# A change to a kernel

A Trainium2 kernel in Tile. Each change is traced through the code before it is run; then its result is given, and at the end why.

## The inputs

From the reference program:

~~~python
kernel_name = 'mk_sandwich_d1_jaxref_r4_3aec03'
~~~

The reference program's inputs, by name, type and shape:

~~~text
L0_attn_x: float32 [8, 512, 512]
L0_attn_W_DKV: float32 [512, 128]
L0_attn_b_DKV: float32 [128]
L0_attn_W_DQ: float32 [512, 128]
L0_attn_b_DQ: float32 [128]
L0_attn_W_UK: float32 [128, 512]
L0_attn_b_UK: float32 [512]
L0_attn_W_UV: float32 [128, 512]
L0_attn_b_UV: float32 [512]
L0_attn_W_UQ: float32 [128, 512]
L0_attn_b_UQ: float32 [512]
L0_attn_W_KR: float32 [512, 32]
L0_attn_b_KR: float32 [32]
L0_attn_W_QR: float32 [512, 32]
L0_attn_b_QR: float32 [32]
L0_attn_W_O: float32 [512, 512]
L0_attn_b_O: float32 [512]
L0_ffn_router_weight: float32 [16, 512]
L0_ffn_e_bias: float32 [16]
L0_ffn_w_up: float32 [16, 512, 256]
L0_ffn_w_down: float32 [16, 256, 512]
L0_ffn_shared_up: float32 [512, 1024]
L0_ffn_shared_down: float32 [1024, 512]
~~~

## The kernel

This version passes the check below. Parts that the changes do not touch are left out, as marked.

~~~python
import itertools
import math
from contextlib import ExitStack
import numpy as np
import concourse.bass as bass
import concourse.tile as tile
from concourse import mybir
from concourse.masks import make_identity
from concourse._compat import with_exitstack
F32 = mybir.dt.float32
AF = mybir.ActivationFunctionType
ALU = mybir.AluOpType
AX = mybir.AxisListType
PSUM = bass.MemoryType.PSUM
P = 128
EPS = 1e-5
NUM_HEADS = 16
HEAD_DIM = 32
N_GROUP = 4
TOPK_GROUP = 2
TOP_K = 2
def rope_table(seq_len, dim):
    pos = np.arange(seq_len, dtype=np.float32)[:, None]
    div = np.exp(np.arange(0, dim, 2, dtype=np.float32) * np.float32(-math.log(10000.0) / dim))
    angle = (pos * div.astype(np.float32)).astype(np.float64)
    pe = np.zeros((seq_len, dim), dtype=np.float32)
    pe[:, 0::2] = np.sin(angle)
    pe[:, 1::2] = np.cos(angle)
    return np.ascontiguousarray(pe.T)
# ... lines 30 to 58 left out
):
    nc = tc.nc
    B, S, D = x.shape
    NE, _, INTER = w_up.shape
    HID = shared_up.shape[1]
    NT = S // P
    NK = D // P
    NI = INTER // P
    NH = HID // P
    NGRP = NUM_HEADS // 4
    SCALE = 1.0 / math.sqrt(HEAD_DIM)
    GSZ = NE // N_GROUP
    HALF = S // 2
    T = B * S
    I32, U32 = mybir.dt.int32, mybir.dt.uint32
    const = ctx.enter_context(tc.tile_pool(name="const", bufs=1))
    small = ctx.enter_context(tc.tile_pool(name="small", bufs=4))
    sh = ctx.enter_context(tc.tile_pool(name="sh", bufs=1))
    ps_o = ctx.enter_context(tc.tile_pool(name="ps_o", bufs=8, space=PSUM))
    dram = ctx.enter_context(tc.tile_pool(name="dram", bufs=1, space=bass.MemoryType.DRAM))
    sb = ctx.enter_context(tc.tile_pool(name="sb", bufs=1))
    until_routed = ExitStack()
    at = until_routed.enter_context(tc.tile_pool(name="at", bufs=1))
    REGION = T + P
    NTILES = (TOP_K * T) // P + NE - 1
    W, NUMBER = D + 2 * NE, D + NE
    table = dram.tile([NE * REGION + P, W], F32, name="table")
    sums = [dram.tile([T + P, D], F32, name=f"sums_{i}") for i in range(2)]
    def load_rows(src, b, name):
        t = sh.tile([P, NT, D], F32, tag="x", name=f"{name}_{b}")
        for i in range(NT):
            nc.sync.dma_start(t[:, i, :], src[b, i * P : (i + 1) * P, :])
        return t
    xs, res = {0: load_rows(x, 0, "x")}, {}
    BLK = HEAD_DIM
    NB = P // BLK
    NV = 2
    NP = 4 - NV
    none = at.tile([P, NB, NV, NT, BLK], F32, tag="pB", name="none")
    none = none.rearrange("p j h c q -> p (j h c q)")[:, 0:W]
    nc.vector.memset(none, 0.0)
    nc.gpsimd.iota(none[:, NUMBER : NUMBER + 1], pattern=[[0, 1]], base=T, channel_multiplier=1,
                   allow_small_or_imprecise_dtypes=True)
    nc.sync.dma_start(table[NE * REGION :, :], none)
    none = table[NE * REGION :, :]
    ao = at.tile([P, NT, W], F32, name="ao")
    nc.gpsimd.memset(ao[:, :, NUMBER + 1 :], 0.0)
    numbers = sb.tile([P, B * NT], F32, name="numbers")
    nc.gpsimd.iota(numbers, pattern=[[P, B * NT]], base=0, channel_multiplier=1,
                   allow_small_or_imprecise_dtypes=True)
    experts_ = sb.tile([P, NE], F32, name="experts")
    nc.gpsimd.iota(experts_, pattern=[[1, NE]], base=0, channel_multiplier=0,
                   allow_small_or_imprecise_dtypes=True)
    ident = const.tile([P, P], F32, name="ident")
    make_identity(nc, ident)
    eps_t = const.tile([P, 1], F32, name="eps_t")
    nc.vector.memset(eps_t, EPS)
    nc.scalar.preload_act_table_set("natural_log_exp_and_others")
    def chunked(src, name, pool):
        t = pool.tile([P, src.shape[0] // P, src.shape[1]], F32, name=name)
        nc.sync.dma_start(t, src.rearrange("(c p) n -> p c n", p=P))
        return t
    def column(src, name):
        t = at.tile([P, 1], F32, name=name)
        nc.sync.dma_start(t, src.rearrange("(p o) -> p o", o=1))
        return t
    def on_all_partitions(src, name):
        n = src.shape[0]
        t = at.tile([P, n], F32, name=name)
        nc.sync.dma_start(t, src.partition_broadcast(P))
        return t
    def content_weights(w, b, name):
        wt = at.tile([P, D], F32, name=f"w_{name}")
        nc.sync.dma_start(wt, w)
        bt = at.tile([P, NGRP], F32, name=f"b_{name}")
        with nc.allow_non_contiguous_dma(reason="a bias of 2 KB, once"):
            nc.sync.dma_start(bt, b.rearrange("(m p) -> p m", p=P))
        return wt, bt
    def rope_weights(w, b, name):
        wt = at.tile([P, NK, HEAD_DIM], F32, name=f"w_{name}")
        nc.sync.dma_start(wt, w.rearrange("(c p) d -> p c d", p=P))
        bt = at.tile([P, 1], F32, name=f"b_{name}")
        for s in range(4):
            nc.sync.dma_start(
                bt[s * HEAD_DIM : (s + 1) * HEAD_DIM, :], b.rearrange("(p o) -> p o", o=1)
            )
        return wt, bt
    wdkv, bdkv = chunked(w_dkv, "wdkv", at), column(b_dkv, "bdkv")
    wdq, bdq = chunked(w_dq, "wdq", at), column(b_dq, "bdq")
    wkr, bkr = rope_weights(w_kr, b_kr, "kr")
    wqr, bqr = rope_weights(w_qr, b_qr, "qr")
    pe = at.tile([P, S], F32, name="pe")
    for s in range(4):
        nc.sync.dma_start(pe[s * HEAD_DIM : (s + 1) * HEAD_DIM, :], pe_t)
    wuk, buk = content_weights(w_uk, b_uk, "uk")
    wuq, buq = content_weights(w_uq, b_uq, "uq")
    for t in (wuq, buq, wqr, bqr):
        nc.vector.tensor_scalar(t, t, SCALE, None, ALU.mult)
    wuv = at.tile([P, D], F32, name="wuv")
    nc.sync.dma_start(wuv, w_uv)
    buv = at.tile([P, NK], F32, name="buv")
    with nc.allow_non_contiguous_dma(reason="a bias of 2 KB, once"):
        nc.sync.dma_start(buv, b_uv.rearrange("(m p) -> p m", p=P))
    wo = chunked(w_o, "wo", at)
    bo = on_all_partitions(b_o, "bo")
    wr = chunked(w_router_t, "wr", at)
    ebias = on_all_partitions(e_bias, "ebias")
    tri = const.tile([P, NE, NE], F32, name="tri")
    nc.vector.memset(tri, 0.0)
    for i in range(1, NE):
        nc.vector.memset(tri[:, i, 0:i], 1.0)
    wsd = const.tile([P, NH, D], F32, name="wsd")
    wsu = const.tile([P, NK, HID], F32, name="wsu")
    slots = [const.tile([P, NT, TOP_K], I32, name=f"slots_{b}") for b in range(B)]
    counts = [const.tile([P, NE], F32, name=f"counts_{i}") for i in range(B + 1)]
    ones = const.tile([P, P], F32, name="ones")
    nc.vector.memset(ones, 1.0)
    nc.vector.memset(counts[0], 0.0)
    earlier = const.tile([P, P], F32, name="earlier")
    nc.gpsimd.memset(earlier, 1.0)
    nc.gpsimd.affine_select(
        out=earlier, in_=earlier, pattern=[[1, P]], compare_op=ALU.is_gt, fill=0.0,
        base=0, channel_multiplier=-1,
    )
    eR = const.tile([P, NE], F32, name="eR")
    nc.gpsimd.iota(eR, pattern=[[REGION, NE]], base=P, channel_multiplier=0,
                   allow_small_or_imprecise_dtypes=True)
    def norm_stats(rows, name):
        n = len(rows)
        mv = small.tile([P, n, 2], F32, tag="mv", name=f"mv_{name}")
        for i, r in enumerate(rows):
            st = small.tile([P, 6], F32, tag="st", name=f"st_{name}_{i}")
            nc.vector.bn_stats(st, r)
            nc.vector.bn_aggr(mv[:, i, :], st)
        rstd = small.tile([P, n], F32, tag="rstd", name=f"rstd_{name}")
        nc.scalar.activation(rstd, mv[:, :, 1], AF.Ln, bias=eps_t)
        nc.scalar.activation(rstd, rstd, AF.Exp, scale=-0.5)
        t = small.tile([P, n], F32, tag="newton", name=f"newton_{name}")
        nc.vector.tensor_tensor(t, rstd, rstd, ALU.mult)
        nc.vector.scalar_tensor_tensor(t, mv[:, :, 1], EPS, t, ALU.add, ALU.mult)
        nc.vector.tensor_scalar(t, t, -0.5, 1.5, ALU.mult, ALU.add)
        nc.vector.tensor_tensor(rstd, rstd, t, ALU.mult)
        off = small.tile(list(rstd.shape), F32, tag="off", name=f"off_{name}")
        nc.vector.scalar_tensor_tensor(off, mv[:, :, 0], -1.0, rstd, ALU.mult, ALU.mult)
        return rstd, off
    def normalize(dst, src, rstd, off, i):
        nc.scalar.activation(
            dst, src, AF.Identity, bias=off[:, i : i + 1], scale=rstd[:, i : i + 1]
        )
    def turn_rows(rows, dstT, i, name):
        pt = ps_o.tile([P, NK, P], F32, tag="o", name=f"pt_{name}_{i}")
        for k in range(NK):
            nc.tensor.transpose(pt[:, k, :], rows[:, i, k * P : (k + 1) * P], ident)
        nc.scalar.copy(dstT[:, :, i * P : (i + 1) * P], pt)
    xnT, lat, vs, kq = {}, {}, {}, {}
    def norm_x(b):
        rstd, off = norm_stats([xs[b][:, i, :] for i in range(NT)], f"a{b}")
        for i in range(NT):
            normalize(xs[b][:, i, :], xs[b][:, i, :], rstd, off, i)
    def turn_x(b, i):
        if i == 0:
            xnT[b] = sh.tile([P, NK, S], F32, tag="xnT", name=f"xnT_{b}")
        turn_rows(xs[b], xnT[b], i, f"a{b}")
        if i == NT - 1:
            del xs[b]
    def project(b, what):
        w, bias = {"ckv": (wdkv, bdkv), "cq": (wdq, bdq)}[what]
        ps = ps_o.tile([P, S], F32, tag="o", name=f"ps_{what}_{b}")
        for k in range(NK):
            nc.tensor.matmul(
                ps, lhsT=w[:, k, :], rhs=xnT[b][:, k, :], start=(k == 0), stop=(k == NK - 1)
            )
        t = at.tile([P, S], F32, tag=what, name=f"{what}_{b}")
        nc.scalar.activation(t, ps, AF.Identity, bias=bias)
        lat[b, what] = t
    def project_rope(b):
        ps = ps_o.tile([P, S], F32, tag="o", name=f"ps_rope_{b}")
        for k in range(NK):
            for s, w in enumerate((wkr, wkr, wqr, wqr)):
                nc.tensor.matmul(
                    ps[s * HEAD_DIM : (s + 1) * HEAD_DIM, :],
                    lhsT=w[:, k, :],
                    rhs=xnT[b][:, k, :],
                    start=(k == 0),
                    stop=(k == NK - 1),
                )
        half = P // 2
        for i, (what, bias) in enumerate((("kr", bkr), ("qr", bqr))):
            r = slice(i * half, (i + 1) * half)
            t = at.tile([P, S], F32, tag=what, name=f"{what}_{b}")[0:half, :]
            nc.vector.scalar_tensor_tensor(t, ps[r, :], bias[r, :], pe[r, :], ALU.add, ALU.mult)
            lat[b, what] = t
    def rope_scores(b, a):
        tiles = []
        for qt in (2 * a, 2 * a + 1):
            ps = ps_o.tile([P, S], F32, tag="o", name=f"ps_rope_{b}_{qt}")
            r0 = qt % 2 * HEAD_DIM
            nc.tensor.matmul(
                ps,
                lhsT=lat[b, "qr"][r0 : r0 + HEAD_DIM, qt * P : (qt + 1) * P],
                rhs=lat[b, "kr"][r0 : r0 + HEAD_DIM, :],
                start=True,
                stop=True,
            )
            tiles.append(ps)
        for qt, ps in zip((2 * a, 2 * a + 1), tiles):
            rope[b, qt] = at.tile([P, S], F32, tag="rope", name=f"rope_{b}_{qt}", bufs=NT)
            nc.scalar.copy(rope[b, qt], ps)
    def values(b, i):
        if i == 0:
            vs[b] = at.tile([P, NT, D], F32, tag="v", name=f"v_{b}")
        ps = ps_o.tile([P, D], F32, tag="o", name=f"ps_v_{b}_{i}")
        nc.tensor.matmul(
            ps, lhsT=lat[b, "ckv"][:, i * P : (i + 1) * P], rhs=wuv, start=True, stop=True
        )
        nc.scalar.copy(vs[b][:, i, :], ps)
    def heads(b, m):
        got = []
        for w, bias, c, tag in (
            (wuk, buk, lat[b, "ckv"], "k"),
            (wuq, buq, lat[b, "cq"], "q"),
        ):
            ps = ps_o.tile([P, S], F32, tag="o", name=f"ps_{tag}_{b}_{m}")
            nc.tensor.matmul(ps, lhsT=w[:, m * P : (m + 1) * P], rhs=c, start=True, stop=True)
            t = at.tile([P, S], F32, tag=tag, name=f"{tag}_{b}_{m}", bufs=2)
            nc.scalar.activation(t, ps, AF.Identity, bias=bias[:, m : m + 1])
            got.append(t)
        kq[b, m] = got
    NSTEP = NGRP * NT
    rope, probs, pTs, ctxs, dens, wides = {}, {}, {}, {}, {}, {}
    last_max, last_turn = {}, []
    turned = [
        dram.tile([P, NB, NV * NT * BLK], F32, name=f"turned_{i}") for i in range(NT)
    ]
    def scores(b, g):
        m, qt = divmod(g, NT)
        k, q = kq[b, m]
        tiles, order = {}, [*range(NP, 4), *range(NP)]
        for h in order:
            tiles[h] = ps_o.tile([P, S], F32, tag="o", name=f"s_{b}_{g}_{h}")
            r0 = h * HEAD_DIM
            nc.tensor.matmul(
                tiles[h],
                lhsT=q[r0 : r0 + HEAD_DIM, qt * P : (qt + 1) * P],
                rhs=k[r0 : r0 + HEAD_DIM, :],
                start=True,
                stop=True,
            )
        pb = at.tile([P, NV, S], F32, tag="pb", name=f"pb_{b}_{g}")
        pr = [pb[:, h, :] for h in range(NV)]
        if NP:
            p = at.tile([P, NP, S], F32, tag="p", name=f"p_{b}_{g}", bufs=2)
            pr = [p[:, h, :] for h in range(NP)] + pr
        nmax = small.tile([P, 4], F32, tag="nmax", name=f"nmax_{b}_{g}")
        if qt == 0:
            dens[b, m] = small.tile([P, NT, 4], F32, tag="den", name=f"den_{b}_{m}")
        for h in order:
            p_h = pr[h]
            last_max[b, g] = nc.vector.tensor_tensor_reduce(
                out=p_h,
                in0=tiles[h],
                in1=rope[b, qt],
                scale=-1.0,
                scalar=3.0e38,
# ... lines 323 to 328 left out
            nc.scalar.activation(
                p_h,
                p_h,
                AF.Exp,
                bias=nmax[:, h : h + 1],
                scale=-1.0,
                accum_out=dens[b, m][:, qt, h : h + 1],
            )
        probs[b, g] = pr, pb
    def in_order(ins, behind, reason):
        tc.add_manual_dep(
            ins.ins,
            behind.ins.name,
            mybir.DependencyInfo(mybir.DependencyClass.NoSync, mybir.DependencyReason.SCHED_ONLY),
            reason=reason,
        )
    def by_vector(b, m):
        return (b, m) != (B - 1, NGRP - 1)
    def turned_probs(b, m):
        if (b, m) not in pTs:
            pT = NP and at.tile([P, NP, NT, S], F32, tag="pT", name=f"pT_{b}_{m}")
            pTb = at.tile([P, NT * NB, NV, NT, BLK], F32, tag="pTb", name=f"pTb_{b}_{m}")
            pTs[b, m] = pT, pTb
        return pTs[b, m]
    def keys_first(b, g, hs):
        m, qt = divmod(g, NT)
        for h in hs:
            pr = probs[b, g][0][h]
            pt = ps_o.tile([P, NT, P], F32, tag="o", name=f"pt_{b}_{g}_{h}")
            for c in range(NT):
                nc.tensor.transpose(pt[:, c, :], pr[:, c * P : (c + 1) * P], ident)
            pT, pTb = turned_probs(b, m)
            if h < NP:
                to = pT[:, h, :, qt * P : (qt + 1) * P]
            else:
                to = pTb[:, qt * NB : (qt + 1) * NB, h - NP].rearrange("p i c q -> p c i q")
                pt = pt.rearrange("p c (i q) -> p c i q", q=BLK)
            if (NP - 1 - h) % 2 == 0:
                nc.scalar.copy(to, pt)
            else:
                nc.vector.tensor_copy(to, pt)
    def blocks(b, g):
        pb, last = probs[b, g][1], last_max.pop((b, g))
        pB = at.tile([P, NB, NV, NT, BLK], F32, tag="pB", name=f"pB_{b}_{g}")
        for h in range(0, NV, 2):
            hs = slice(h, min(h + 2, NV))
            turn = nc.vector.transpose(
                pB[:, :, hs].rearrange("p j h c q -> p (h c) j q"),
                pb[:, hs].rearrange("p h (c j q) -> p (h c) j q", j=NB, q=BLK),
            )
            in_order(turn, last, "the exponentials take a while")
        last_turn.append(turn)
        to = turned[g % NT].rearrange("(j k) i x -> i k j x", k=BLK)
        for i in range(NB):
            nc.sync.dma_start(
                to[i], pB[i * BLK : (i + 1) * BLK].rearrange("k j h c q -> k j (h c q)")
            )
    def put_together(b, g):
        m, qt = divmod(g, NT)
        to = turned_probs(b, m)[1][:, qt * NB : (qt + 1) * NB]
        return nc.sync.dma_start(to.rearrange("p i h c q -> p i (h c q)"), turned[qt])
    def denominators(b, m):
        rden = small.tile([P, NT, 4], F32, tag="rden", name=f"rden_{b}_{m}")
        nc.vector.reciprocal(rden, dens.pop((b, m)))
        wide = at.tile([P, NT, P], F32, tag="wide", name=f"wide_{b}_{m}")
        nc.gpsimd.tensor_copy(
            wide.rearrange("p t (h d) -> p t h d", h=4),
            rden.unsqueeze(3).to_broadcast([P, NT, 4, HEAD_DIM]),
        )
        wides[b, m] = wide
    def turn_denominators(b, m, pt=None):
        wide = wides.pop((b, m))
        if pt is None:
            pt = ps_o.tile([P, NT, P], F32, tag="o", name=f"pt_d_{b}_{m}")
        for i in range(NT):
            nc.tensor.transpose(pt[:, i, :], wide[:, i, :], ident)
        ctxs[b, m] = at.tile([P, S], F32, tag="ctx", name=f"ctx_{b}_{m}", bufs=NGRP)
        nc.scalar.copy(ctxs[b, m], pt.rearrange("p t q -> p (t q)"))
    def weighted_sum(b, m, ps=None):
        if ps is None:
            ps = ps_o.tile([P, S], F32, tag="o", name=f"o_{b}_{m}")
        pT, pTb = pTs.pop((b, m))
        for c in range(NT):
            for h in range(4):
                r0 = h * HEAD_DIM
                col = (4 * m + h) * HEAD_DIM
                to = ps[r0 : r0 + HEAD_DIM, :]
                nc.tensor.matmul(
                    to if h < NP else to.rearrange("p (n q) -> p n q", q=BLK),
                    lhsT=vs[b][:, c, col : col + HEAD_DIM],
                    rhs=pT[:, h, c, :] if h < NP else pTb[:, :, h - NP, c, :],
                    start=(c == 0),
                    stop=(c == NT - 1),
                )
        nc.vector.tensor_tensor(ctxs[b, m], ps, ctxs[b, m], ALU.mult)
    def bias_out():
        wide = at.tile([P, NK, P], F32, tag="wide", name="wide_b")
        ps = ps_o.tile([P, D], F32, tag="o", name="ps_bias")
        for k in range(NK):
            nc.gpsimd.tensor_copy(wide[:, k, :], buv[:, k : k + 1].to_broadcast([P, P]))
            nc.tensor.matmul(
                ps, lhsT=wide[:, k, :], rhs=wo[:, k, :], start=(k == 0), stop=(k == NK - 1)
            )
        nc.vector.tensor_tensor(bo, bo, ps, ALU.add)
    xT, sc_, chosen_ = {}, {}, {}
    def project_out(b, i):
        if i == 0:
            res[b] = load_rows(x, b, "res")
        ps = ps_o.tile([P, D], F32, tag="o", name=f"ps_ao_{b}_{i}")
        for c in range(NK):
            out_of_group(ps, b, c, i)
        nc.vector.tensor_tensor(ao[:, i, 0:D], ps, bo, ALU.add)
    def store_x(b, i, rows):
        stored[b, i] = nc.sync.dma_start(out[b, i * P : (i + 1) * P, :], rows)
    stored = {}
    def residual(b):
        rows = [ao[:, i, 0:D] for i in range(NT)]
        rstd, off = norm_stats(rows, f"o{b}")
        for i, r in enumerate(rows):
            normalize(r, r, rstd, off, i)
            xb = res[b][:, i, :]
            nc.vector.tensor_tensor(xb, xb, r, ALU.add)
            store_x(b, i, xb)
    def norm_f(b):
        rstd, off = norm_stats([res[b][:, i, :] for i in range(NT)], f"f{b}")
        for i in range(NT):
            normalize(ao[:, i, 0:D], res[b][:, i, :], rstd, off, i)
        del res[b]
    def turn_f(b, i):
        if i == 0:
            xT[b] = sh.tile([P, NK, S], F32, tag="xT", name=f"xT_{b}", bufs=2)
        turn_rows(ao, xT[b], i, f"f{b}")
    def last_sequence(prev, fill):
        b = B - 1
        xT[b] = sh.tile([P, NK, S], F32, tag="xnT", name=f"xT_{b}")
        pt_den = ps_o.tile([P, NT, P], F32, tag="o", name=f"pt_d_{b}_last")
        ps_ctx = ps_o.tile([P, S], F32, tag="o", name=f"o_{b}_last")
        acc = [None] * NT
        def most(i):
            acc[i] = ps_o.tile([P, D], F32, tag="o", name=f"ps_acc_{i}")
            nc.tensor.matmul(acc[i], lhsT=ones[0:1, :], rhs=bo[0:1, :], start=True, stop=False)
            for c in range(NK - 1):
                out_of_group(acc[i], b, c, i)
        denominators(b, NGRP - 1)
        for i in range(2):
            most(i)
        keys_first(*prev, range(4))
        turn_denominators(b, NGRP - 1, pt_den)
        weighted_sum(b, NGRP - 1, ps_ctx)
        for i in range(NT):
            if i > 1:
                most(i)
            out_of_group(acc[i], b, NK - 1, i)
        for i in range(NT):
            ps, row, xb = acc[i], ao[:, i, 0:D], res[b][:, i, :]
# ... lines 484 to 488 left out
        for i in range(NT):
            turn_rows(ao, xT[b], i, f"f{b}")
            if i > 0:
                logits(b, i - 1)
            if i < NT - 1:
                fill(1.7)
        logits(b, NT - 1)
        sigmoid(b)
        groups(b)
# ... lines 498 to 503 left out
    def out_of_group(ps, b, c, i):
        nc.tensor.matmul(
            ps,
            lhsT=ctxs[b, c][:, i * P : (i + 1) * P],
            rhs=wo[:, c, :],
            start=(c == 0 and b < B - 1),
            stop=(c == NK - 1),
        )
    def top(values, n, k, per, name):
# ... lines 513 to 515 left out
        gt = sb.tile(shape, F32, tag=f"gt{n}", name=f"gt_{name}")
        nc.vector.tensor_tensor(gt, other, this, ALU.is_gt)
        eq = sb.tile(shape, F32, tag=f"eq{n}", name=f"eq_{name}")
        nc.vector.tensor_tensor(eq, other, this, ALU.is_equal)
        before = tri[:, 0:n, 0:n].unsqueeze(1).to_broadcast(shape)
        nc.vector.tensor_tensor(eq, eq, before, ALU.mult)
        nc.vector.tensor_tensor(gt, gt, eq, ALU.add)
        chosen = sb.tile([P, per, n], F32, tag=f"chosen{n}", name=f"chosen_{name}", bufs=2)
        nc.vector.tensor_reduce(chosen, gt, AX.X, ALU.add)
        nc.vector.tensor_scalar(chosen, chosen, float(k), None, ALU.is_lt)
        return chosen
    def logits(b, i):
        if i == 0:
            ps = ps_o.tile([P, S], F32, tag="o", name=f"ps_r_{b}")
            sc_[b] = ps[:, 0 : NT * NE].rearrange("p (t e) -> p t e", e=NE)
        for k in range(NK):
            nc.tensor.matmul(
                sc_[b][:, i, :],
                lhsT=xT[b][:, k, i * P : (i + 1) * P],
                rhs=wr[:, k, :],
                start=(k == 0),
                stop=(k == NK - 1),
            )
    def sigmoid(b):
        sc = sb.tile([P, NT, NE], F32, tag="sc", name=f"sc_{b}")
        nc.scalar.activation(sc, sc_[b], AF.Exp, scale=-1.0)
        nc.vector.tensor_scalar(sc, sc, 1.0, None, ALU.add)
        nc.vector.reciprocal(sc, sc)
        sc_[b] = sc
    def groups(b):
        sc = sc_[b]
        s = sb.tile([P, NT, NE], F32, tag="sm", name=f"s_{b}")
        nc.vector.tensor_tensor(s, sc, ebias.unsqueeze(1).to_broadcast([P, NT, NE]), ALU.add)
        assert GSZ == 4
        sg = s.rearrange("p t (g e) -> p (t g) e", e=GSZ)
        two = sb.tile([P, NT * N_GROUP, 6], F32, tag="two", name=f"two_{b}")
# ... lines 552 to 554 left out
        gs = sb.tile([P, NT, N_GROUP], F32, tag="gs", name=f"gs_{b}")
        nc.vector.tensor_reduce(gs.rearrange("p t g -> p (t g)"), two, AX.X, ALU.max)
        gm = top(gs, N_GROUP, TOPK_GROUP, NT, f"g_{b}")
        gmb = gm.rearrange("p t g -> p (t g)").unsqueeze(2).to_broadcast([P, NT * N_GROUP, GSZ])
        nc.vector.tensor_tensor(sg, sg, gmb, ALU.mult)
        nc.vector.tensor_scalar(sg, sg, 0.0, None, ALU.add)
        chosen_[b] = (s, sb.tile([P, NT, NE], F32, tag="chosen", name=f"chosen_{b}"))
    def experts(b):
        s, chosen = chosen_[b]
        best = sb.tile([P, NT, 8], F32, tag="best", name=f"best_{b}")
        where = sb.tile([P, NT, 8], U32, tag="where", name=f"where_{b}")
# ... lines 566 to 568 left out
        nth = sb.tile([P, NT, TOP_K], F32, tag="nth", name=f"nth_{b}")
        nc.vector.tensor_copy(nth, where[:, :, 0:TOP_K])
        shape = [P, NT, NE]
        second = sb.tile(shape, F32, tag="mine", name=f"second_{b}")
        for j, t in enumerate((chosen, second)):
            nc.vector.tensor_tensor(
                t, experts_.unsqueeze(1).to_broadcast(shape),
# ... lines 576 to 578 left out
    def weights(b):
        chosen = chosen_[b][1]
        comb = ao[:, :, D:NUMBER]
        nc.vector.tensor_tensor(comb, chosen, sc_[b], ALU.mult)
        total = sb.tile([P, NT], F32, tag="total", name=f"total_{b}")
        nc.vector.tensor_reduce(total, comb, AX.X, ALU.add)
        nc.vector.tensor_scalar(total, total, 1e-20, None, ALU.add)
        nc.vector.reciprocal(total, total)
        last = nc.vector.tensor_tensor(
            comb, comb, total.unsqueeze(2).to_broadcast([P, NT, NE]), ALU.mult
        )
        number = nc.vector.tensor_copy(
# ... lines 591 to 593 left out
    def assign(b):
        chosen = chosen_[b][1]
        cum = sb.tile([P, NT + 1, NE], F32, tag="cum", name=f"cum_{b}")
# ... lines 597 to 599 left out
        ps = ps_o.tile([P, S], F32, tag="o", name=f"ps_pos_{b}")
        pos = ps[:, 0 : (NT + 1) * NE].rearrange("p (t e) -> p t e", e=NE)
        nc.tensor.matmul(pos, lhsT=ones, rhs=cum, start=True, stop=False)
        nc.tensor.matmul(pos[:, 0:NT, :], lhsT=earlier, rhs=chosen, start=False, stop=True)
        nc.vector.tensor_tensor(counts[b + 1], pos[:, NT, :], counts[b], ALU.add)
        base = sb.tile([P, NE], F32, tag="base", name=f"base_{b}")
        nc.vector.tensor_tensor(base, counts[b], eR, ALU.add)
        slot = sb.tile([P, NT, NE], F32, tag="slot", name=f"slot_{b}")
# ... lines 608 to 610 left out
        mine = sb.tile([P, NT, NE], F32, tag="mine", name=f"mine_{b}")
        nc.vector.tensor_tensor(mine, slot, chosen, ALU.mult)
        pl = sb.tile([P, NT, TOP_K], F32, tag="place", name=f"place_{b}")
        total = sb.tile([P, NT], F32, tag="stotal", name=f"stotal_{b}")
# ... lines 615 to 618 left out
    def unordered(put):
        tc.declare_no_dep(put.ins, group="scatter", reason="the scatters write different rows")
        tc.add_to_no_dep_group("scatter", put.ins)
    def scatter(idx, src):
        unordered(
            nc.gpsimd.indirect_dma_start(
                out=table[:, :],
                out_offset=bass.IndirectOffsetOnAxis(ap=idx, axis=0),
                in_=src,
                in_offset=None,
            )
        )
    def load_shared():
        for w, src in ((wsu, shared_up), (wsd, shared_down)):
            yield nc.sync.dma_start(w, src.rearrange("(c p) n -> p c n", p=P))
    def clear():
        todo = [(1, c) for c in range(T // P + 1)] + [(0, T // P)]
        todo += [(0, c) for c in range((2 * B - LATE) * NT // 2, B * NT)]
        todo += [(None, e) for e in range(NE)]
        for i, c in todo:
            if i is None:
                yield nc.sync.dma_start(table[c * REGION : c * REGION + P, :], none)
            else:
                yield nc.sync.dma_start(sums[i][c * P : (c + 1) * P, :], none[:, 0:D])
    def send(b, i):
        for j in range(TOP_K):
            scatter(slots[b][:, i, j : j + 1], ao[:, i, :])
    hT, ysum = {}, {}
    def shared_up_chunk(b, a, i):
        if i == 0:
            hT[b] = sh.tile([P, NH, HALF], F32, tag="hT", name=f"hT_{b}_{a}")
        ps = ps_o.tile([P, S], F32, tag="o", name=f"h_{b}_{a}_{i}")
# ... lines 651 to 660 left out
    def shared_down_tile(b, a, t, half, finish):
        c = b * NT + 2 * a + t
        if half == 0:
            ysum[c] = ps_o.tile([P, D], F32, tag="o", name=f"y_{b}_{a}_{t}")
# ... lines 665 to 674 left out
    def store_shared(ps, c):
        y = sh.tile([P, D], F32, tag="ysh", name=f"ysh_{c}")
        nc.scalar.copy(y, ps)
        nc.sync.dma_start(sums[0][c * P : (c + 1) * P, :], y)
    UP, DOWN = 1.72, 3.43
    def shared_list(k, finish):
        b, a = divmod(k, 2)
        got = [(UP, lambda i=i: shared_up_chunk(b, a, i)) for i in range(NH)]
        got += [
            (DOWN, lambda t=t, i=i: shared_down_tile(b, a, t, i, finish))
            for t in range(NT // 2)
            for i in range(2)
        ]
        return got
    def plan():
        n = counts[B]
        t = sb.tile([P, NE], I32, tag="base", name="tiles_i")
        nc.vector.tensor_scalar(t, n, float(P - 1), None, ALU.add)
        nc.vector.tensor_scalar(t, t, P.bit_length() - 1, None, ALU.logical_shift_right)
        tiles = sb.tile([P, NE], F32, tag="sc", name="tiles")
        nc.vector.tensor_copy(tiles, t)
        ends = sb.tile([P, NE, NE], F32, tag="slot", name="ends")
# ... lines 697 to 699 left out
        first = sb.tile([P, NE], F32, tag="sm", name="first")
        nc.vector.tensor_reduce(first, ends, AX.X, ALU.add)
        last = sb.tile([P, NE], F32, tag="chosen", name="last")
        nc.vector.tensor_tensor(last, first, tiles, ALU.add)
        got = sb.tile([P, 3], F32, tag="stotal", name="got")
        cmp = sb.tile([P, NE], F32, tag="mine", name="cmp")
# ... lines 706 to 721 left out
        spread = at.tile([P, NT, P], F32, tag="wide", name="spread")[:, 0:3]
        for i in range(3):
            nc.vector.tensor_scalar(spread[:, i, :], ident, got[:, i : i + 1], None, ALU.mult)
        ps = ps_o.tile([P, S], F32, tag="o", name="ps_plan")[:, 0 : 3 * P]
# ... lines 726 to 728 left out
        expert = sb.tile([P, NTILES], F32, tag="expert", name="expert")
        nc.vector.tensor_copy(expert, ps[:, 0:NTILES])
        lists = sb.tile([P, 3, NTILES], I32, tag="lists", name="lists")
# ... lines 732 to 736 left out
        row = sb.tile([P, NTILES], F32, tag="row", name="row")
# ... lines 738 to 746 left out
    NBUF = 3
    def routed(rt, lists, expert):
        xg, xgT, hg, share, to = {}, {}, {}, {}, {}
        sets = []
        for i in range(NBUF):
            sets.append((
                rt.tile([P, NK, INTER], F32, name=f"set_up_{i}"),
                rt.tile([P, NI, D], F32, name=f"set_down_{i}"),
            ))
        def fetch_rows(j):
            row = nc.sync.value_load(lists[0:1, 0, j : j + 1], min_val=0, max_val=NE * REGION)
            xg[j] = rt.tile([P, W], F32, tag="xg", name=f"xg_{j}", bufs=4)
            nc.sync.dma_start(xg[j], table[bass.ds(row, P), :])
        def fetch_weights(j):
            e = nc.sync.value_load(lists[0:1, 1, j : j + 1], min_val=0, max_val=NE - 1)
            load = nc.sync.value_load(lists[0:1, 2, j : j + 1], min_val=0, max_val=1)
            wu, wd = sets[j % NBUF]
            nc.sync.dma_start(
                wu, w_up[bass.ds(e, 1)].rearrange("o (c p) i -> p (o c) i", p=P), cond=load
            )
            nc.sync.dma_start(
                wd, w_down[bass.ds(e, 1)].rearrange("o (c p) d -> p (o c) d", p=P), cond=load
            )
        def turn(j):
            pt = ps_o.tile([P, NK, P], F32, tag="o", name=f"pt_g_{j}")
            for k in range(NK):
                nc.tensor.transpose(pt[:, k, :], xg[j][:, k * P : (k + 1) * P], ident)
            xgT[j] = rt.tile([P, NK, P], F32, tag="xgT", name=f"xgT_{j}", bufs=4)
            nc.scalar.copy(xgT[j], pt)
            each = rt.tile([P, NE], F32, tag="each", name=f"each_{j}", bufs=2)
            share[j] = rt.tile([P, 1], F32, tag="share", name=f"share_{j}", bufs=4)
# ... lines 778 to 781 left out
            to[j] = rt.tile([P, 1], I32, tag="to", name=f"to_{j}", bufs=6)
            nc.vector.tensor_copy(to[j], xg[j][:, NUMBER : NUMBER + 1])
        def up(j):
            ph = ps_o.tile([P, S], F32, tag="o", name=f"hg_{j}")
# ... lines 786 to 794 left out
            h = rt.tile([P, NI * P], F32, tag="hgT", name=f"hgT_{j}", bufs=4)
# ... lines 796 to 798 left out
        def down(j):
            py = ps_o.tile([P, D], F32, tag="o", name=f"yg_{j}")
            for i in range(NI):
                nc.tensor.matmul(
                    py,
                    lhsT=hg[j][:, i * P : (i + 1) * P],
# ... lines 805 to 808 left out
            y = rt.tile([P, D], F32, tag="y", name=f"y_{j}", bufs=4)
            nc.vector.tensor_scalar(y, py, share[j], None, ALU.mult)
            nc.gpsimd.indirect_dma_start(
                out=sums[j % 2][:, :],
                out_offset=bass.IndirectOffsetOnAxis(ap=to[j], axis=0),
# ... lines 814 to 817 left out
        AHEAD = 3
# ... lines 819 to 834 left out
    SLOTS, LEAD = 10, 9
    def rows_of(t, c):
        return t[c * P : (c + 2) * P, :].rearrange("(t p) d -> p t d", p=P)
    def load_sums(c):
        acc_[c] = end.tile([P, 2, 2, D], F32, tag="end", name=f"end_{c}", bufs=SLOTS)
        for i in range(2):
            nc.sync.dma_start(acc_[c][:, i], rows_of(sums[i], c))
    def complete(c, tiles=(0, 1), shared=None):
        acc = acc_[c][:, 0]
        k = slice(tiles[0], tiles[-1] + 1)
        nc.vector.tensor_tensor(acc[:, k], acc[:, k], acc_[c][:, 1, k], ALU.add)
        if shared is not None:
            nc.vector.tensor_tensor(acc[:, tiles[0]], acc[:, tiles[0]], shared, ALU.add)
        rstd, off = norm_stats([acc[:, t] for t in tiles], f"y{c}_{tiles[0]}")
        for i, t in enumerate(tiles):
            normalize(acc[:, t], acc[:, t], rstd, off, i)
        b, i = divmod(c, NT)
        rows = out[b, (i + tiles[0]) * P : (i + tiles[-1] + 1) * P, :]
        add = nc.gpsimd.dma_start(
            rows.rearrange("(t p) d -> p t d", p=P), acc[:, k], accum_op=ALU.add
        )
        for t in tiles:
            tc.add_manual_dep(
# ... lines 858 to 862 left out
    LATE = 3
    BUDGET = 5.4
    MM = 0.858
    waiting = []
    def beside(b, g):
        now, e, n = [], b - 1, b + 1
        add = lambda cost, f, *args: now.append((cost, lambda: f(*args)))
        if e >= 0:
            if g in (2, 3):
                for i in (2 * g - 4, 2 * g - 3):
                    add(4 * MM, project_out, e, i)
            if g == 4:
                add(0, residual, e)
            if g == 5:
                add(0, norm_f, e)
            if g == 6:
                for i in range(NT):
                    add(0.44, turn_f, e, i)
            if g == 7:
                for i in range(NT):
                    add(0.9, logits, e, i)
                add(0, sigmoid, e)
                add(0, groups, e)
            if g == 8:
                add(0, experts, e)
            if g == 9:
                add(0, weights, e)
            if g == 10:
                add(0.5, assign, e)
            if g in (11, 12):
                for i in (2 * g - 22, 2 * g - 21):
                    add(0, send, e, i)
        if b < B:
            m, r = divmod(g, NT)
            if g == 0:
                add(MM, rope_scores, b, 1)
            if g == 1:
                for i in range(NT):
                    add(MM, values, b, i)
            if r == 2 and m + 1 < NGRP:
                add(2 * MM, heads, b, m + 1)
        if n < B:
            if g == 6:
                now.append((0, lambda: xs.__setitem__(n, load_rows(x, n, "x"))))
            if g == 8:
                add(0, norm_x, n)
            if g in (9, 10):
                for i in (2 * g - 18, 2 * g - 17):
                    add(0.44, turn_x, n, i)
            if g == 11:
                add(4 * MM, project, n, "cq")
            if g == 12:
                add(4 * MM, project, n, "ckv")
            if g == 13:
                add(4 * MM, project_rope, n)
            if g == 14:
                add(2 * MM, heads, n, 0)
            if g == 15:
                add(MM, rope_scores, n, 0)
        return now
    with tc.manual_schedule(engines={mybir.EngineType.PE}):
        norm_x(0)
        for i in range(NT):
            turn_x(0, i)
        for what in ("ckv", "cq"):
            project(0, what)
        project_rope(0)
        heads(0, 0)
        rope_scores(0, 0)
        def fill(room):
            while waiting and room > 0:
                cost, f, _ = waiting.pop(0)
                f()
                room -= cost
# ... lines 937 to 939 left out
        for b in range(B):
            for g in range(NSTEP):
                scores(b, g)
                now = beside(b, g)
                spent = sum(cost for cost, _ in now)
                at_hand = (b, g // NT - 1) if g >= NT else (b - 1, NGRP - 1)
                sum_up = g % NT == 1 and at_hand in pTs
                spent += 4 * MM * sum_up
                if g % NT == 0 and at_hand in dens:
                    denominators(*at_hand)
                    now.append((0.44, lambda h=at_hand: turn_denominators(*h)))
                room = min(max(room, -1.0), 1.7) + BUDGET - spent
                more = []
                while waiting and (room > 0 or g == 5 and waiting[0][2] < 2 * b - 4):
                    more.append(waiting.pop(0)[0:2])
                    room -= more[-1][0]
                if sum_up:
                    before, now, more = (more if g == 1 else now + more), (now if g == 1 else []), []
                    for cost, f in before:
                        f()
                    weighted_sum(*at_hand)
                if prev is not None:
                    keys_first(*prev, range(NP))
                    if by_vector(prev[0], prev[1] // NT):
                        moved = put_together(*prev)
                if by_vector(b, g // NT):
                    blocks(b, g)
                for cost, f in now + more:
                    f()
                if not by_vector(b, g // NT) and g < NSTEP - 1:
                    keys_first(b, g, range(NP, 4))
                prev = b, g
                if g == 7 and b > 0:
                    for k in (2 * b - 2, 2 * b - 1):
                        if k < 2 * B - LATE:
                            waiting += [(*w, k) for w in shared_list(k, store_shared)]
                if (b > 0 or g in (6, 9)) and moved is not None:
                    for ins in itertools.islice(spare, 1):
                        in_order(ins, moved, "others are waited for")
                if b == B - 1 and g == 11:
                    res[b] = load_rows(x, b, "res")
        while waiting[0][0] == UP:
# ... lines 982 to 987 left out
    for k in range(2 * B - LATE, 2 * B):
        def one(ps, c):
            complete(c - c % 2, (c % 2,), ps)
        for n, (cost, f) in enumerate(shared_list(k, one)):
            items.append((f, 2 * k if n == NH + 3 else None))
            if len(items) > 6 and n % 2 == 1:
                c = next(early, None)
                if c is not None:
                    items.append((lambda c=c: complete(c), c))
    assert next(early, None) is None
    order = [c for _, c in items if c is not None]
    acc_ = {}
    until_tail = ExitStack()
    rt = until_tail.enter_context(tc.tile_pool(name="rt", bufs=1))
# ... lines 1002 to 1004 left out
    end = ctx.enter_context(tc.tile_pool(name="end", bufs=1))
    with tc.manual_schedule(engines={mybir.EngineType.PE, mybir.EngineType.SP}):
        n = 0
        for f, c in [(None, None)] * LEAD + items:
            if f is not None:
                f()
            if (f is None or c is not None) and n < len(order):
                load_sums(order[n])
                n += 1
_INS = [
# ... lines 1015 to 1022 left out
def kernel(**inputs):
# ... lines 1024 to 1027 left out
    def give(name, a):
        arrays[name] = np.ascontiguousarray(a)
        args.append(
            nc.dram_tensor(name, a.shape, mybir.dt.from_np(a.dtype), kind="ExternalInput").ap()
        )
    for name in _INS:
        a = np.asarray(inputs[name])
        give(f"in_{name}_dram", a.T if name == "L0_ffn_router_weight" else a)
    shape = tuple(inputs["L0_attn_x"].shape)
    give("pe_dram", rope_table(shape[1], HEAD_DIM))
    args.append(nc.dram_tensor("out_0_dram", shape, F32, kind="ExternalOutput").ap())
    with tile.TileContext(nc) as tc:
        sandwich_kernel(tc, *args)
    r = run_bass_kernel_spmd(nc, [arrays], core_ids=[0])
    return r.results[0]["out_0_dram"]
~~~

## The check

Each version is built for the chip and then run in the instruction-level simulator with its race detector on. The run must end, and the outputs must be finite and agree with the reference within bounds. A version can fail by a data race, a semaphore race, a deadlock, NaN or inf, wrong values, a read of memory that it has not written, or a refusal by the build. The simulator fills memory that was never written with NaN and refuses most reads of bytes that still belong to an earlier tile. Tile gives a tile its slot at its first write; tiles of one tag take their slots in the order in which the code first writes them, while other ready work may be reordered; a deadlock over slots is found when the kernel is built.

## Change 1, to the kernel above

~~~diff
--- before.py
+++ after.py
@@ -134,25 +134,24 @@
         with nc.allow_non_contiguous_dma(reason="a bias of 2 KB, once"):
             nc.sync.dma_start(bt, b.rearrange("(m p) -> p m", p=P))
         return wt, bt
-    def rope_weights(w, b, name):
+    brope = at.tile([P, 1], F32, name="b_rope")
+    def rope_weights(w, b, s, name):
         wt = at.tile([P, NK, HEAD_DIM], F32, name=f"w_{name}")
         nc.sync.dma_start(wt, w.rearrange("(c p) d -> p c d", p=P))
-        bt = at.tile([P, 1], F32, name=f"b_{name}")
-        for s in range(4):
-            nc.sync.dma_start(
-                bt[s * HEAD_DIM : (s + 1) * HEAD_DIM, :], b.rearrange("(p o) -> p o", o=1)
-            )
-        return wt, bt
+        nc.sync.dma_start(
+            brope[s * HEAD_DIM : (s + 1) * HEAD_DIM, :], b.rearrange("(p o) -> p o", o=1)
+        )
+        return wt
     wdkv, bdkv = chunked(w_dkv, "wdkv", at), column(b_dkv, "bdkv")
     wdq, bdq = chunked(w_dq, "wdq", at), column(b_dq, "bdq")
-    wkr, bkr = rope_weights(w_kr, b_kr, "kr")
-    wqr, bqr = rope_weights(w_qr, b_qr, "qr")
-    pe = at.tile([P, S], F32, name="pe")
-    for s in range(4):
+    wkr = rope_weights(w_kr, b_kr, 2, "kr")
+    wqr = rope_weights(w_qr, b_qr, 3, "qr")
+    pe = at.tile([P // 2, S], F32, name="pe")
+    for s in range(2):
         nc.sync.dma_start(pe[s * HEAD_DIM : (s + 1) * HEAD_DIM, :], pe_t)
     wuk, buk = content_weights(w_uk, b_uk, "uk")
     wuq, buq = content_weights(w_uq, b_uq, "uq")
-    for t in (wuq, buq, wqr, bqr):
+    for t in (wuq, buq, wqr, brope[3 * HEAD_DIM :, :]):
         nc.vector.tensor_scalar(t, t, SCALE, None, ALU.mult)
     wuv = at.tile([P, D], F32, name="wuv")
     nc.sync.dma_start(wuv, w_uv)
@@ -161,7 +160,14 @@
         nc.sync.dma_start(buv, b_uv.rearrange("(m p) -> p m", p=P))
     wo = chunked(w_o, "wo", at)
     bo = on_all_partitions(b_o, "bo")
-    wr = chunked(w_router_t, "wr", at)
+    wr = at.tile([P, NK, BLK], F32, name="wr")
+    nc.gpsimd.memset(wr, 0.0)
+    nc.sync.dma_start(wr[:, :, 0:NE], w_router_t.rearrange("(c p) n -> p c n", p=P))
+    parts = at.tile([P, NE], F32, name="parts")
+    for c in range(NK):
+        r = slice(c * BLK, c * BLK + NE)
+        nc.vector.tensor_copy(parts[c * BLK : (c + 1) * BLK, :],
+                              ident[c * BLK : (c + 1) * BLK, r])
     ebias = on_all_partitions(e_bias, "ebias")
     tri = const.tile([P, NE, NE], F32, name="tri")
     nc.vector.memset(tri, 0.0)
@@ -233,26 +239,32 @@
         lat[b, what] = t
     def project_rope(b):
         ps = ps_o.tile([P, S], F32, tag="o", name=f"ps_rope_{b}")
-        for k in range(NK):
-            for s, w in enumerate((wkr, wkr, wqr, wqr)):
+        for k in range(0, NK, 2):
+            for s in range(4):
+                c = k + s // 2
                 nc.tensor.matmul(
                     ps[s * HEAD_DIM : (s + 1) * HEAD_DIM, :],
-                    lhsT=w[:, k, :],
-                    rhs=xnT[b][:, k, :],
+                    lhsT=(wkr, wqr)[s % 2][:, c, :],
+                    rhs=xnT[b][:, c, :],
                     start=(k == 0),
-                    stop=(k == NK - 1),
+                    stop=(k + 2 >= NK),
                 )
         half = P // 2
-        for i, (what, bias) in enumerate((("kr", bkr), ("qr", bqr))):
-            r = slice(i * half, (i + 1) * half)
-            t = at.tile([P, S], F32, tag=what, name=f"{what}_{b}")[0:half, :]
-            nc.vector.scalar_tensor_tensor(t, ps[r, :], bias[r, :], pe[r, :], ALU.add, ALU.mult)
+        both = at.tile([P, S], F32, tag="wide", name=f"both_{b}")[0:half, :]
+        nc.scalar.activation(both, ps[half:, :], AF.Identity, bias=brope[half:, :])
+        nc.vector.tensor_tensor(both, ps[0:half, :], both, ALU.add)
+        for i, what in enumerate(("kr", "qr")):
+            r = slice(i * HEAD_DIM, (i + 1) * HEAD_DIM)
+            t = at.tile([P, S], F32, tag=what, name=f"{what}_{b}")
+            nc.vector.tensor_tensor(t[0:HEAD_DIM, :], both[r, :], pe[r, :], ALU.mult)
+            for s in range(1, 4 if b > 0 else 1):
+                nc.sync.dma_start(t[s * HEAD_DIM : (s + 1) * HEAD_DIM, :], t[0:HEAD_DIM, :])
             lat[b, what] = t
-    def rope_scores(b, a):
+    def rope_scores(b, qts):
         tiles = []
-        for qt in (2 * a, 2 * a + 1):
+        for qt in qts:
             ps = ps_o.tile([P, S], F32, tag="o", name=f"ps_rope_{b}_{qt}")
-            r0 = qt % 2 * HEAD_DIM
+            r0 = qt * HEAD_DIM if b > 0 else 0
             nc.tensor.matmul(
                 ps,
                 lhsT=lat[b, "qr"][r0 : r0 + HEAD_DIM, qt * P : (qt + 1) * P],
@@ -261,7 +273,7 @@
                 stop=True,
             )
             tiles.append(ps)
-        for qt, ps in zip((2 * a, 2 * a + 1), tiles):
+        for qt, ps in zip(qts, tiles):
             rope[b, qt] = at.tile([P, S], F32, tag="rope", name=f"rope_{b}_{qt}", bufs=NT)
             nc.scalar.copy(rope[b, qt], ps)
     def values(b, i):
@@ -343,7 +355,7 @@
             reason=reason,
         )
     def by_vector(b, m):
-        return (b, m) != (B - 1, NGRP - 1)
+        return b > 0 and (b, m) != (B - 1, NGRP - 1)
     def turned_probs(b, m):
         if (b, m) not in pTs:
             pT = NP and at.tile([P, NP, NT, S], F32, tag="pT", name=f"pT_{b}_{m}")
@@ -532,9 +544,27 @@
             nc.tensor.matmul(
                 sc_[b][:, i, :],
                 lhsT=xT[b][:, k, i * P : (i + 1) * P],
-                rhs=wr[:, k, :],
+                rhs=wr[:, k, 0:NE],
                 start=(k == 0),
                 stop=(k == NK - 1),
+            )
+    def partial_logits(b):
+        ps = ps_o.tile([P, S], F32, tag="o", name=f"ps_rp_{b}")
+        for k in range(NK):
+            nc.tensor.matmul(
+                ps[k * BLK : (k + 1) * BLK, :], lhsT=wr[:, k, :], rhs=xT[b][:, k, :],
+                start=True, stop=True,
+            )
+        t = at.tile([P, S], F32, tag="wide", name=f"rp_{b}")
+        nc.scalar.copy(t, ps)
+        sc_[b] = t
+    def sum_logits(b):
+        t = sc_[b]
+        ps = ps_o.tile([P, S], F32, tag="o", name=f"ps_r_{b}")
+        sc_[b] = ps[:, 0 : NT * NE].rearrange("p (t e) -> p t e", e=NE)
+        for i in range(NT):
+            nc.tensor.matmul(
+                sc_[b][:, i, :], lhsT=t[:, i * P : (i + 1) * P], rhs=parts, start=True, stop=True
             )
     def sigmoid(b):
         sc = sb.tile([P, NT, NE], F32, tag="sc", name=f"sc_{b}")
@@ -878,9 +908,9 @@
             if g == 6:
                 for i in range(NT):
                     add(0.44, turn_f, e, i)
+                add(MM, partial_logits, e)
             if g == 7:
-                for i in range(NT):
-                    add(0.9, logits, e, i)
+                add(0.9, sum_logits, e)
                 add(0, sigmoid, e)
                 add(0, groups, e)
             if g == 8:
@@ -894,8 +924,8 @@
                     add(0, send, e, i)
         if b < B:
             m, r = divmod(g, NT)
-            if g == 0:
-                add(MM, rope_scores, b, 1)
+            if g == 0 and b == 0:
+                add(2 * MM, rope_scores, b, (2, 3))
             if g == 1:
                 for i in range(NT):
                     add(MM, values, b, i)
@@ -914,11 +944,11 @@
             if g == 12:
                 add(4 * MM, project, n, "ckv")
             if g == 13:
-                add(4 * MM, project_rope, n)
+                add(2 * MM, project_rope, n)
             if g == 14:
                 add(2 * MM, heads, n, 0)
             if g == 15:
-                add(MM, rope_scores, n, 0)
+                add(MM, rope_scores, n, range(NT))
         return now
     with tc.manual_schedule(engines={mybir.EngineType.PE}):
         norm_x(0)
@@ -928,7 +958,7 @@
             project(0, what)
         project_rope(0)
         heads(0, 0)
-        rope_scores(0, 0)
+        rope_scores(0, (0, 1))
         def fill(room):
             while waiting and room > 0:
                 cost, f, _ = waiting.pop(0)
~~~

### Trace

1. The hunks in order.
 - `rope_weights` now takes `s` and fills 32 rows of a shared `brope` [128,1]. `pe` becomes [64,S], and the scaling loop touches `brope[96:]`.
 - `wr` becomes [P,NK,32], zeroed and then loaded in columns 0:NE. `parts` [P,NE] is copied from `ident`.
 - `project_rope` puts four 32-row column tiles in one bank with two chunk halves, adds them through `both` (tag `wide`), and spreads rows by DMA when `b > 0`.
 - `rope_scores` takes a list of `qts`; `r0` becomes `qt * 32` for `b > 0` and 0 otherwise.
 - `by_vector` becomes false for all of `b == 0`.
 - `logits` slices `wr`. `partial_logits` (tag `wide`, one bank) and `sum_logits` are new.
 - `beside` and the prologue get new calls and costs.

2. Is `brope` read only where it is written? Calls with s=2 and s=3 write rows 64..95 (`b_kr`) and 96..127 (`b_qr`). Rows 0..63 stay unwritten. The reads are `brope[half:, :]`, rows 64..127, and the scaling of rows 96..127. All of these bytes have a DMA writer ahead of them in the code, so Tile orders them.

3. Is the `project_rope` sum right? D = 16·32 = 512, so NK = 4 and k takes 0 and 2. At k=0, s=0,1 use chunk 0 and s=2,3 use chunk 1. At k=2 they use chunks 2 and 3, with stop when k+2 >= 4.
 - Quadrants 0 and 2 hold the kr halves; quadrants 1 and 3 hold the qr halves. Each quadrant has one group. By the Trainium skill's PSUM page, `first_mm` clears bits only over the bank and the quadrants written, so the four groups in one bank do not disturb each other.
 - `both` takes ps[64:] plus bias, then ps[0:64] is added: rows 0..31 are kr and 32..63 are qr. The vector add has one PSUM input.
 - The multiplication reads `both[r]` and `pe[r]`, both from partition 0 or both from 32, which is one quadrant for the two SBUF inputs. The values hold.

4. Are all rows of `kr` and `qr` that are read also written? For b=0 only rows 0..31 are written and r0=0. For b>0, s=1,2,3 copy rows 0..31 to 32..127, and r0 is 0, 32, 64, 96. Every row read has a writer. For b=0 the scores cover (0,1) in the prologue and (2,3) at g=0. For later sequences g=15 of the previous one covers all four. `rope` has NT slots. Coverage is complete.

5. Is the partial logits path sound? With four groups of four, NE = 16, and `wr` is zero in columns 16..31. `partial_logits` writes four quadrants of 32 rows, each with a single start-and-stop matmul. `parts[32c+j, e]` is `ident[32c+j, 32c+e]`, which is 1 where j = e. Its four copies cover all 128 rows, so `sum_logits` adds the four chunks. Its matmuls write disjoint columns and each finishes its own group; a later clear does not remove data. This closes.

6. Can tag `wide`, one slot, jam? The denominators at g=4 are turned in g=4. `rp` is written at g=6 and read at g=7, and the next denominators come at g=8. `both` is written and read within g=13, between the uses at g=12 and at g=0. Each reader precedes the next first write. Sizes are all 2048 bytes per partition for S=512. The position of `bias_out` is left out.

7. With `by_vector` false for b=0, which writer fills `pTb(0, m)`? `blocks` and `put_together` drop out, along with their DMA trips. The replacement is:
 `if not by_vector(b, g // NT) and g < NSTEP - 1: keys_first(b, g, range(NP, 4))`
 NP = 2, so heads 2 and 3 go through PE. First trip: b=0, g=0 writes `pTb[:, 0:4]` for both heads. Next trip, at g=1: `keys_first(0, 0, range(2))` fills pT heads 0 and 1, then heads 2 and 3 of g=1 follow. At g=4, `keys_first(0, 3, range(2))` ends the first group.

8. Could the early first write of `pTb(0,1)` at g=4 deadlock? `pTb` has one slot, and `weighted_sum(0,0)` reads the old tile at g=5. The copies of g=4 wait for it, on Vector (h=2) and Scalar (h=3), holding two of the eight PSUM slots. PE goes on: scores at g=5 take four slots, which are released by reductions that can be scheduled ahead of the blocked copies, then the sum takes its slot. Its inputs are all available, since pT is complete after step g=4. No cycle shows in the printed lines.

9. What about the last trip of b=0, g = 15 = NSTEP − 1? NSTEP = NGRP·NT = 4·4 = 16 for S=512.
 - In g=15 `blocks` is not called, and the guard `g < NSTEP - 1` is 15 < 15, false. `keys_first(0, 15, range(2, 4))` is skipped.
 - Then `prev = (0, 15)`. At b=1, g=0: `keys_first(*prev, range(NP))` turns heads 0 and 1 only. `by_vector(0, 3)` is false, so `put_together(0, 15)` is skipped too.
 - The guard existed for the very last step, where `last_sequence` calls `keys_first(*prev, range(4))`. That function fixes `b = B - 1` and serves only the last sequence. No printed line does the same for (0, 15), and the loop body in which b moves from 0 to 1 is printed whole from `scores(b, g)` on.

10. Is the missing part read? At b=1, g=1: `at_hand = (0, 3)`, which is in `pTs` since g=12, so `weighted_sum(0, 3)` runs. For h=2 and 3 its rhs is `pTb[:, :, h - NP, c, :]` over all 16 entries of the second dimension. Entries 0..11 were written at g=12,13,14; entries 12..15 were never written in this tile. The single slot held `pTb(0, 2)` before, so those bytes still belong to an earlier tile. The simulator refuses such a read. This needs B > 1, which `beside(b - 1)`, `counts[b + 1]` and the `2 * b - 4` test all assume; with B = 1 the step would be the last sequence's own.

11. Remaining places. `moved` is no longer set during b=0; its start value is in left-out lines, so nothing is concluded. The `spare` steps at g=6 and g=9 of b=0 then issue nothing. `pb`, with one slot, is read by PE transposes in the same step, so its reuse is ordered; for (0,15) no transpose reads it.

12. Weighing. The rope split, the partial logits and the `wide` reuse close. The fault of steps 9 and 10 does not depend on the schedule: the four entries have no writer in any order, and the matmul for keys chunk 0, head 2 already reads them. Nothing earlier in the printed code fails first. Forecast: the simulator stops at `weighted_sum(0, 3)` with a read of `pTb` bytes that this tile never wrote.

Verdict before the run: it reads memory that it has not written, or goes out of bounds (chance of passing: 4 in 100).

### Result

The version read memory that it had not written, or went out of bounds.

~~~text
RuntimeError: Attempt to read data for sbuf tensor pTb_0_3_1044 (id: 154) accessed memory that's potentially conflicting with
  - pTb_0_2_793 (line 362, id: 131)
~~~

## Trying a fix

Steps 9 and 10 found it: `pTb_0_3` misses the writes of heads 2 and 3 at step (0, 15), so `weighted_sum(0, 3)` reads entries 12..15, bytes last held by `pTb_0_2`, the message's other tensor. The guard must exempt only the last step of sequence `B - 1`.

~~~diff
--- before.py
+++ after.py
@@ -997,5 +997,5 @@
                 for cost, f in now + more:
                     f()
-                if not by_vector(b, g // NT) and g < NSTEP - 1:
+                if not by_vector(b, g // NT) and (b, g) != (B - 1, NSTEP - 1):
                     keys_first(b, g, range(NP, 4))
                 prev = b, g
~~~

The two `keys_first` calls for (0, 15) now cover all four heads before `weighted_sum(0, 3)`. The restored call takes two more PSUM tiles after the four of `rope_scores`; its copies go into an already placed `pTb`, so no new slot wait closes a cycle. The last sequence keeps its own path. The remaining risk is a fault that the early stop hid, such as in the later order of `spare` or the rope rows of sequence 1. Chance of passing: 86 in 100.

The patched version passed the check.

The run confirms that the patched version passes the whole check; it was not run on a chip. The patch cures the fault: `keys_first(0, 15, range(NP, 4))` now supplies the missing writes, and the final step of sequence `B - 1` is still left to `last_sequence`. It gives up no part of the change and adds no order beyond that of the restored work. No other printed place carries the same slip.

## Why change 1 failed

The deciding rule comes from the check: most reads of bytes that still belong to an earlier tile are refused, this matmul's among them. The missing writer comes from the code.

In the kernel before the change, `by_vector(0, 3)` was true, so the DMA path filled these entries. The skip was meant for the last sequence alone.

A chip would be harmed: the matmul would use the earlier group's probabilities for the last 128 queries of heads 14 and 15 of sequence 0 (from the code; not run).

The trace in hindsight. Steps 9 and 10 decided it, and both hold. The pass with only the guard changed bears them out.

Step 11 rests on a guess: "issue nothing" needs `moved` to start as None, and that line is left out. Step 6 leaves the place of `bias_out` open for the same reason. The deadlock doubt of step 8 is settled by the build and by the patched version's full run, which keeps the early first write of `pTb(0, 1)`.

Step 10's condition that B exceeds 1 is borne out: with B = 1, `last_sequence` would have filled the entries. The lines that step 10 names for it do not show it: no call `beside(b - 1)` is printed, and `counts` has B + 1 tiles, so `counts[b + 1]` is in range for B = 1 too.

To carry over. When a change to a predicate moves cases from one producer of a tile to another, check every guard written for the cases that the second producer served before, and count the tile's written entries for each case moved, over all its trips, the last included.
